# A change to a kernel

A Trainium2 kernel in raw Bass. Each change is traced through the code before it is run; then its result is given, and at the end why.

## The inputs

From the reference program:

~~~python
kernel_name = 'mk_perceiver_d1_seqx_r4_2cc050'
~~~

The reference program's inputs, by name, type and shape:

~~~text
x: float32 [128, 32, 256]
ctx_1024: float32 [128, 257, 256]
L0_xattn_w_sim: float32 [768]
L0_xattn_b_sim: float32 [1]
L0_xattn_W_qv: float32 [1024, 256]
L0_xattn_b_qv: float32 [256]
L0_attn_A: float32 [256, 16, 16]
L0_attn_Bp: float32 [256, 16]
L0_attn_Cp: float32 [256, 16]
L0_attn_Dp: float32 [256]
L0_attn_Wg: float32 [256, 256]
L0_attn_bg: float32 [256]
L0_attn_gamma: float32 [256]
L0_attn_beta: float32 [256]
L0_ffn_fast_b: float32 [16, 16]
L0_ffn_w_fc: float32 [1024, 256]
L0_ffn_w_proj: float32 [256, 1024]
L0_ffn_u: float32 [1024, 16]
L0_ffn_v: float32 [16, 256]
L0_ffn_gate: float32 []
~~~

## The kernel

This version passes the check below. Parts that the changes do not touch are left out, as marked.

~~~python
from contextlib import ExitStack
import numpy as np
import concourse.bass as bass
from concourse import mybir
F32 = mybir.dt.float32
F32R = mybir.dt.float32r
ALU = mybir.AluOpType
ACT = mybir.ActivationFunctionType
AX = mybir.AxisListType
P = 128
EPS = 1e-5
def at_least(eng, sem, count):
    if isinstance(count, int) and count <= 0:
        return
    eng.wait_ge(sem, count)
def known(eng, count):
    return count if isinstance(count, int) else eng.snap(eng.to_reg(count))
def own_waits(eng, ident_made):
    eng.wait_ge(ident_made, 2)
def perceiver_layer(nc, x, ctx, w_sim, b_sim, W_qv, b_qv, A, Bp, Cp, Dp, Wg, bg, gamma, beta,
                    fast_b, w_fc, w_proj, u, v, gate, out):
    BATCH, L, D = x.shape
    J = ctx.shape[1]
    JT = (J - 1) // P
    KD = D // P
    NB = P // L
    GROUPS = BATCH // NB
    N = A.shape[1]
    HID = w_fc.shape[0]
    MT = HID // P
    RANK = u.shape[1]
    CQ = D // NB
    CH = 4
    TOK = CH * P
    CHUNKS = GROUPS // CH
    LAG = L - 1
# ... lines 37 to 39 left out
    gated_dram = nc.dram_tensor("gated_tokens", [BATCH * L, D], F32, kind="Internal").ap()
    scan_dram = nc.dram_tensor("scan_tokens", [BATCH * L, D], F32, kind="Internal").ap()
    SHIFTS = 8
    impulse_dram = nc.dram_tensor("impulse", [D, SHIFTS, 2 * L], F32, kind="Internal").ap()
# ... lines 44 to 46 left out
        return bass.AP(tensor=vector.tensor, offset=vector.offset, ap=[[0, P]] + [list(d) for d in vector.ap])
    with ExitStack() as whole:
        def sb(name, shape, dt=F32, scope=whole):
            return scope.enter_context(nc.sbuf_tensor(name, shape, dt))
        def ps(name, scope, shape=(P, 512)):
            return scope.enter_context(nc.psum_tensor(name, list(shape), F32))
        def sem(name):
            return whole.enter_context(nc.semaphore(name))
        resid = sb("resid", [P, GROUPS, D])
        scan_x = sb("scan_x", [P, BATCH, CQ])
        toeplitz = sb("toeplitz", [P, CQ, P])
        ident = sb("ident", [P, P])
        fc_T = sb("fc_T", [P, KD, HID], F32R)
        proj_T = sb("proj_T", [P, MT, D], F32R)
        fc_scale = sb("fc_scale", [P, MT])
        proj_scale = sb("proj_scale", [P, KD])
        low_in = sb("low_in", [P, KD, P], F32R)
        low_out = sb("low_out", [P, HID], F32R)
# ... lines 65 to 73 stand in the diff
        y_stored2 = sem("y_stored2")
        y_stored3 = sem("y_stored3")
        toeplitz_loaded = sem("toeplitz_loaded")
        below = sb("below", [P, HID])
        y_second = below[:, :].rearrange("p (r d) -> p r d", r=CH)
# ... lines 79 to 93 left out
        def scales(dve, scale, width, columns, nth):
            dve.wait_ge(sums_done, nth)
            dve.tensor_scalar(scale, scale, 1.0 / width, 1e-5, ALU.mult, ALU.max).then_inc(scales_done, 1)
            dve.wait_ge(scales_done, nth)
            for i, half in enumerate((0.5, -0.5)):
                ins = dve.tensor_scalar(thresholds[:, i, columns], scale, half, None, ALU.mult)
            ins.then_inc(thresholds_done, 1)
        def ternary(dve, i, nth):
            w = fc_in[:, i, :] if i < MT else proj_in[:, i - MT, :]
            b = below[:, 0:D] if i < MT else below[:, :]
            dve.wait_ge(thresholds_done, nth)
            at_least(dve, ternary_done, i)
            dve.tensor_scalar(b, w, thresholds[:, 1, i:i + 1], None, ALU.is_lt).then_inc(below_done, 1)
# ... lines 107 to 112 stand in the diff
            free_proj = proj_in[:, :, :].rearrange("p k h -> p (k h)")
            SQUARES = KD * N * N
            states = free_fc[:, 0:KD * (L + 1) * N].rearrange("p (k l n) -> p k l n", k=KD, l=L + 1)
# ... lines 116 to 125 left out
            w1_all = sb("w1_all", [P, D], scope=s1)
            bqv_all = sb("bqv_all", [P, D], scope=s1)
            bg_all = sb("bg_all", [P, D], scope=s1)
# ... lines 129 to 132 left out
            hc = [sb(f"hc{p}", [P, D], scope=s1) for p in range(2)]
            hc_probT = [sb(f"hc_probT{p}", [P, 2, 2, P], scope=s1) for p in range(2)]
# ... lines 135 to 150 stand in the diff
            rstd1 = sb("rstd1", [P, 1], scope=s1)
# ... lines 152 to 177 left out
            gate_ps = ps("gate_ps", s1)
            consts_loaded = sem("consts_loaded")
            late_loaded = sem("late_loaded")
            states_in = sem("states_in")
# ... lines 182 to 188 stand in the diff
            wgT_ready = sem("wgT_ready")
# ... lines 190 to 228 left out
            gate_in_ready = sem("gate_in_ready")
            tanh_done = sem("tanh_done")
# ... lines 231 to 271 left out
            def _(sp):
# ... lines 273 to 297 left out
                sp.dma_start(bg_all[:, :], everywhere(bg)).then_inc(late_loaded, 16)
                sp.dma_start(beta_all[:, :], everywhere(beta)).then_inc(late_loaded, 16)
                sp.dma_start(gamma_all[:, :], everywhere(gamma)).then_inc(late_loaded, 16)
                sp.dma_start(d_sb[:, :], Dp.rearrange("(k p) -> p k", p=P),
                             allow_slow_non_contiguous=True).then_inc(late_loaded, 16)
                sp.dma_start(a_sb[:, :, :], A.rearrange("(k p) n m -> p k (n m)", p=P)).then_inc(states_in, 16)
# ... lines 304 to 316 stand in the diff
                    if inside or g + 2 < GROUPS:
                        at_least(sp, hc_ready, g + 1)
                        load_x(g + 2, p)
                        at_least(sp, attended, g + 1)
                        load_ctx(g + 2, p)
                        at_least(sp, hq_ready, g + 1)
                        load_end(g + 2, p)
                    if has_c:
                        at_least(sp, gated_ready, g - 1)
                        sp.dma_start(gated_dram[bass.ds((g - 2) * P, P), :], gated[p][:, :]
                                     ).then_inc(gated_stored[p], 16)
                for i in range(2):
                    step(i, 0, ())
# ... lines 330 to 336 stand in the diff
                        scan_load_pair(base)
                    step(base, 1, ())
# ... lines 339 to 349 left out
                def toeplitz_load(q):
                    for first in range(0, L, SHIFTS):
                        src = bass.AP(tensor=impulse_dram.tensor, offset=q * CQ * SHIFTS * 2 * L + LAG - first,
# ... lines 353 to 357 left out
                for i in range(GROUPS - 2, GROUPS, 2):
# ... lines 359 to 362 left out
                    step(i + 1, 0, ())
# ... lines 364 to 373 stand in the diff
                def turn_context(g, p, b):
                    at_least(pe, ctxT_copied, g * 4 + b - 1)
                    for c in range(KD):
                        for t in range(JT):
                            mm = pe.transpose(turn_ps[b % 2][:, (c * JT + t) * P:(c * JT + t + 1) * P],
                                              ctxn[p][:, b, t, c * P:(c + 1) * P], ident[:, :])
                    mm.then_inc(ctx_turned, 1)
                def step(base, k, _):
# ... lines 382 to 479 left out
            def _(act):
                def step(base, k, _):
# ... lines 482 to 522 left out
                    if has_a:
# ... lines 524 to 528 left out
                        act.activation(prob[p][:, :], score_ps[:, 0:J], ACT.Exp, bias=neg_max[:, 0:1],
                                       accum_out=row_sum[:, 0:1]).then_inc(exp_done, 1)
# ... lines 531 to 537 stand in the diff
                        act.activation(top_e[:, :], best[:, :], ACT.Exp, bias=neg_top[:, 0:1])
                        at_least(act, top_done, g)
                        act.activation(top_eT[:, :], bestT[:, :], ACT.Exp, bias=neg_top[:, 0:1],
# ... lines 541 to 565 left out
                def step(base, k, state_steps):
                    g, p, has_a, has_b, has_c = stages(base, k)
                    inside = not isinstance(g, int)
                    if has_a:
                        if not inside and g == 0:
                            pool.wait_ge(endsT_ready, 1)
                        at_least(pool, scored, g)
                        pool.tensor_copy(ctxT[:, :, :, J - 1],
                                         endsT[:, :, bass.ds(g * NB, NB)].rearrange("p k b -> p b k")
                                         ).then_inc(end_placed, 1)
                    if has_c:
                        at_least(pool, z_ready, g - 2)
                        inverse_deviation(rstd2[:, :], ve2[:, :], ve2_done, rstd2_done, g - 1)
                    if not inside and g == STATE_START:
                        pool.wait_ge(states_in, 16 * STATE_LOADS)
                    for s in state_steps:
                        state_product((base - STATE_START + k) * STEPS + s)
                        if s == 0:
                            break
                    if inside or g + 1 < GROUPS:
                        at_least(pool, hc_ready, g + 1)
                        inverse_deviation(rstd1[:, :], ve1[:, :], ve1_done, rstd1_done, g + 2)
                    if has_c:
                        at_least(pool, z_ready, g - 1)
                        r = resid[:, bass.ds(g - 2, 1), :].rearrange("p a d -> p (a d)")
                        pool.tensor_tensor(r, r, beta_all[:, :], ALU.add).then_inc(beta_added, 1)
                    for s in list(state_steps)[1:]:
                        state_product((base - STATE_START + k) * STEPS + s)
                    if not inside and g == 0:
                        pool.wait_ge(late_loaded, 16 * LATE)
                        add_bqv(0)
                    if inside or g + 1 < GROUPS:
                        add_bqv(g + 1)
                    if not inside and g < FIRST:
                        part = CQ // FIRST
                        pool.memset(toeplitz[:, g * part:(g + 1) * part, :], 0.0).then_inc(zeroed, 1)
# ... lines 602 to 609 left out
            def _(dve):
# ... lines 611 to 623 left out
                def normalise1(g, p, count):
# ... lines 625 to 630 left out
                    dve.tensor_scalar(hc[p][:, :], resid[:, bass.ds(g, 1), :].rearrange("p a d -> p (a d)"),
                                      mv1[:, 0:1], rstd1[:, 0:1], ALU.subtract, ALU.mult).then_inc(hc_ready, 1)
# ... lines 633 to 639 stand in the diff
                    dve.tensor_scalar(s1_b[p][:, :], s1_dot[:, :], bsim_all[:, 0:1], None, ALU.add).then_inc(s1_ready, 1)
                def state_sum(count):
                    at_least(dve, v_next_ready, count + 1)
                    at_least(dve, state_kept, count)
                    dve.tensor_reduce(v_new[:, :, :], v_next[:, :, :, :], AX.X, ALU.add).then_inc(v_new_ready, 1)
# ... lines 645 to 648 left out
                def step(base, k, state_steps):
# ... lines 650 to 710 left out
                    if has_b:
# ... lines 712 to 714 left out
                        dve.tensor_tensor(hcqT[:, :, :], hqbT[:, 0, :, :],
                                          hc_probT[o][:, 0, :, :], ALU.mult).then_inc(hcqT_ready, 1)
                    for s in list(state_steps)[:1]:
                        state_keep((base - STATE_START + k) * STEPS + s)
# ... lines 719 to 725 stand in the diff
# ... lines 726 to 729 left out
                    for s in list(state_steps)[1:]:
                        state_sum((base - STATE_START + k) * STEPS + s)
# ... lines 732 to 738 stand in the diff
# ... lines 739 to 742 left out
                        dve.tensor_scalar(pick[:, :], same_batch[:, :], top_e[:, 0:1], top_rec[:, 0:1],
                                          ALU.mult, ALU.mult).then_inc(pick_ready, 1)
# ... lines 745 to 748 left out
                def impulse_response():
# ... lines 750 to 756 left out
                    dve.scalar_tensor_tensor(out=impulse[:, :, LAG], in0=d_sb[:, :], scalar=1.0, in1=impulse[:, :, LAG],
                                             op0=ALU.add, op1=ALU.add).then_inc(imp_first, 1)
                    dve.wait_ge(imp_first, 1)
                    dve.tensor_scalar(impulse[:, :, LAG:LAG + L], impulse[:, :, LAG:LAG + L], 0.5, None, ALU.mult).then_inc(impulse_ready, 1)
                dve.wait_ge(x_loaded[0], 16)
                layer_norm1(0, 0, 0)
# ... lines 763 to 771 stand in the diff
            fbT = sb("fbT", [RANK, RANK], scope=two)
            gate_all = sb("gate_all", [P, 1], scope=two)
            u_scaled = sb("u_scaled", [P, MT, RANK], scope=two)
            u_rec = sb("u_rec", [P, MT], scope=two)
# ... lines 776 to 785 stand in the diff
            u_done = sem("u_done")
            low_product = sem("low_product")
# ... lines 788 to 791 left out
            BANK = 4
            W_LOADS = 4
            SCANS = CQ // BANK
            TURNS = 2 * MT * KD // BANK + MT // BANK
# ... lines 796 to 843 stand in the diff
                        if m % BANK == 0:
                            at_least(pe, w_copied, turn - 1)
                        mm = pe.transpose(wturn_ps[turn % 2][:, (m % BANK) * P:(m % BANK + 1) * P],
                                          fc_in[:, m, c * P:(c + 1) * P], ident[:, :])
                        if m % BANK == BANK - 1:
                            mm.then_inc(w_turned, 1)
                            turn += 1
                pe.wait_ge(ternary_done, MT + KD)
                for m in range(0, MT, 2):
                    at_least(pe, w_copied, turn - 1)
                    for i in range(2):
                        for c in range(KD):
                            mm = pe.transpose(wturn_ps[turn % 2][:, (i * KD + c) * P:(i * KD + c + 1) * P],
# ... lines 857 to 860 left out
                for m in range(MT):
                    if m % BANK == 0:
                        at_least(pe, w_copied, turn - 1)
                    mm = pe.transpose(wturn_ps[turn % 2][:, (m % BANK) * P:(m % BANK + 1) * P],
                                      u_parts[:, m, :, :, :].rearrange("p q h r -> p (q h r)"), ident[:, :])
                    if m % BANK == BANK - 1:
                        mm.then_inc(w_turned, 1)
# ... lines 868 to 877 stand in the diff
                        act.wait_ge(w_turned, turn + 1)
                        act.copy(fc_T[:, c, half * 512:(half + 1) * 512], wturn_ps[turn % 2][:, :]).then_inc(w_copied, 1)
                        turn += 1
                for m in range(0, MT, 2):
                    act.wait_ge(w_turned, turn + 1)
                    act.copy(proj_T[:, m:m + 2, :].rearrange("p m d -> p (m d)"), wturn_ps[turn % 2][:, :]).then_inc(w_copied, 1)
                    turn += 1
                for half in range(MT // BANK):
                    act.wait_ge(w_turned, turn + 1)
# ... lines 887 to 894 stand in the diff
                for i in range(MT, MT + KD):
                    ternary(dve, i, 2)
                dve.wait_ge(w_loaded, 16 * W_LOADS)
                dve.wait_ge(u_steps, 1)
                for m in range(MT):
                    ins = dve.tensor_scalar(u_scaled[:, m, :], u_in[:, m, :], u_rec[:, m:m + 1], None, ALU.mult)
# ... lines 901 to 917 left out
                for q in range(4):
                    ins = dve.tensor_copy(li[:, :, q, 0, :], c_full[:, :, :])
                ins.then_inc(c_steps, 1)
                dve.wait_ge(c_steps, 2)
                for q in range(4):
# ... lines 923 to 931 stand in the diff
            lr_parts = sb("lr_parts", [P, TOK], F32R, scope=three)
# ... lines 933 to 936 left out
# ... lines 937 to 962 stand in the diff
# ... lines 963 to 992 left out
                def step(c):
                    if has(c, -1):
                        at_least(sp, out_ready, 2 * c)
                        sp.dma_start(out_tok[bass.ds((c - 1) * TOK, TOK), :].rearrange("(r p) d -> p r d", p=P),
                                     resid[:, bass.ds((c - 1) * CH, CH), :]).then_inc(out_stored, 16)
                    if has(c, 3):
                        load_y(c + 3)
# ... lines 1000 to 1011 left out
            def _(pe):
# ... lines 1013 to 1060 left out
                def step(c):
                    for m in range(MT):
                        if has(c, 0):
                            hidden(c, m)
                        if m == BEHIND and has(c, 1):
                            turn_in(c + 1)
                        if m < BEHIND and has(c, -1):
                            project(c - 1, MT - BEHIND + m)
                        if m >= BEHIND and has(c, 0):
                            project(c, m - BEHIND)
                        if m in (4, 5) and has(c, -1):
                            turn_back(c - 1, m - 4)
                        if m == 6 and has(c, 1):
                            low_rank(c + 1)
                turn_in(0)
                low_rank(0)
# ... lines 1077 to 1089 stand in the diff
                        ins = act.copy(part_of(xn_hi, c, k), xt_ps[k][:, :])
                    ins.then_inc(xn_hi_done, 1)
                def low_rank_hi(c):
                    at_least(act, lr_summed, c + 1)
                    at_least(act, lr_done, c)
                    act.copy(lr_hi[:, :], lr_ps[:, :]).then_inc(lr_hi_done, 1)
# ... lines 1096 to 1112 left out
                def step(c):
                    for m in range(MT):
                        if has(c, 0):
                            if m == 7 and has(c, 1):
                                low_rank_hi(c + 1)
                            relu_tile(c, m)
                            if m >= 1:
                                square_hi(c, m - 1)
                        if m == 0 and has(c, -1):
                            square_hi(c - 1, MT - 1)
                        if m == BEHIND - 1 and has(c, -1):
                            result_scaled(c - 1)
# ... lines 1125 to 1151 stand in the diff
                    at_least(pool, proj_tile, tile(c, m) + 1 - MT)
                    pool.tensor_tensor(sq_lo[:, m, :], sq[m % SQ], sq_hi[:, m, :].bitcast(F32), ALU.subtract
                                       ).then_inc(sq_lo_done, 1)
# ... lines 1155 to 1234 stand in the diff
                        ins = dve.tensor_tensor(part_of(xn_lo, c, k), xt_ps[k][:, :], part_of(xn_hi, c, k).bitcast(F32),
                                                ALU.subtract)
                    ins.then_inc(xn_lo_done, 1)
# ... lines 1238 to 1247 left out
                def result(c, half):
                    at_least(dve, back_turned, 2 * c + half + 1)
                    bank = (lr_ps, back_ps)[half]
# ... lines 1251 to 1253 left out
                def step(c):
                    for m in range(MT):
# ... lines 1256 to 1286 stand in the diff
        'L0_attn_Bp', 'L0_attn_Cp', 'L0_attn_Dp', 'L0_attn_Wg', 'L0_attn_bg', 'L0_attn_gamma', 'L0_attn_beta',
# ... lines 1288 to 1304 left out
~~~

## The check

Each version is built for the chip and then run in the instruction-level simulator with its race detector on. The run must end, and the outputs must be finite and agree with the reference within bounds. A version can fail by a data race, a semaphore race, a deadlock, NaN or inf, wrong values, a read of memory that it has not written, or a refusal by the build. The simulator fills memory that was never written with NaN and refuses most reads of bytes that still belong to an earlier tile.

## Change 1, to the kernel above

~~~diff
--- before.py
+++ after.py
@@ -65,9 +65,16 @@
         minus_lo = sb("minus_lo", [P, 1])
         neg_half = sb("neg_half", [P, 4])
         gamma_all = sb("gamma_all", [P, D])
+        xn = sb("xn", [P, CH, D])
+        bn_y, bn_x = (sb(n, [P, CH, 6]) for n in ("bn_y", "bn_x"))
+        mv_y, mv_x = (sb(n, [P, CH, 2]) for n in ("mv_y", "mv_x"))
+        ve_y, ve_x = (sb(n, [P, CH]) for n in ("ve_y", "ve_x"))
+        rstd_y, rstd_x = (sb(n, [P, CH]) for n in ("rstd_y", "rstd_x"))
+        shift_y = sb("shift_y", [P, CH])
         y_in = sb("y_in", [P, CH, D])
         ident_made = sem("ident_made")
         scan_loaded = sem("scan_loaded")
+        gated_stored = [sem(f"gated_stored{p}") for p in range(2)]
         y_loaded = sem("y_loaded")
         y_second_loaded = sem("y_second_loaded")
         y_stored1 = sem("y_stored1")
@@ -107,6 +114,13 @@
             dve.wait_ge(below_done, i + 1)
             dve.scalar_tensor_tensor(out=w, in0=w, scalar=thresholds[:, 0, i:i + 1], in1=b,
                                      op0=ALU.is_gt, op1=ALU.subtract).then_inc(ternary_done, 1)
+        def scan_load(sp, first_group, groups):
+            for q in range(NB):
+                rows = gated_dram[bass.ds(first_group * P, groups * P), :]
+                src = bass.AP(tensor=rows.tensor, offset=rows.offset + q * CQ,
+                              ap=[[D, L], [L * D, groups * NB], [1, CQ]])
+                sp.dma_start(scan_x[q * L:(q + 1) * L, bass.ds(first_group * NB, groups * NB), :],
+                             src).then_inc(scan_loaded, 16)
         with ExitStack() as one:
             s1 = one
             free_fc = fc_in[:, :, :].rearrange("p m d -> p (m d)")
@@ -135,16 +149,13 @@
             hcwT = sb("hcwT", [P, KD, P], scope=s1)
             prob = [sb(f"prob{p}", [P, J], scope=s1) for p in range(2)]
             pick = sb("pick", [P, P], scope=s1)
-            hq = sb("hq", [P, D], scope=s1)
-            hb = sb("hb", [P, D], scope=s1)
             hqbT = sb("hqbT", [P, 2, KD, P], scope=s1)
             hcqT = sb("hcqT", [P, KD, P], scope=s1)
             z = sb("z", [P, D], scope=s1)
             zT = sb("zT", [P, KD, P], scope=s1)
-            gate_in = sb("gate_in", [P, D], scope=s1)
-            gate_th = sb("gate_th", [P, D], scope=s1)
+            gate_in, gate_th, dots = (y_in[:, i, :] for i in range(3))
+            hq, hb = (xn[:, i, :] for i in range(2))
             gated = [sb(f"gated{p}", [P, D], scope=s1) for p in range(2)]
-            dots = sb("dots", [P, D], scope=s1)
             bn1 = sb("bn1", [P, 6], scope=s1)
             mv1 = sb("mv1", [P, 2], scope=s1)
             ve1 = sb("ve1", [P, 1], scope=s1)
@@ -182,7 +193,6 @@
             x_loaded = [sem(f"x_loaded{p}") for p in range(2)]
             ctx_loaded = [sem(f"ctx_loaded{p}") for p in range(2)]
             end_loaded = [sem(f"end_loaded{p}") for p in range(2)]
-            gated_stored = [sem(f"gated_stored{p}") for p in range(2)]
             masks_made = sem("masks_made")
             zeroed = sem("zeroed")
             wg_turned = sem("wg_turned")
@@ -304,13 +314,6 @@
                 sp.dma_start(v_new[:, :, :], Bp.rearrange("(k p) n -> p k n", p=P)).then_inc(states_in, 16)
                 sp.dma_start(states[:, :, 0, :], Bp.rearrange("(k p) n -> p k n", p=P)).then_inc(states_in, 16)
                 sp.dma_start(c_sb[:, :, :], Cp.rearrange("(k p) n -> p k n", p=P)).then_inc(states_in, 16)
-                def scan_load(first_group, groups):
-                    for q in range(NB):
-                        rows = gated_dram[bass.ds(first_group * P, groups * P), :]
-                        src = bass.AP(tensor=rows.tensor, offset=rows.offset + q * CQ,
-                                      ap=[[D, L], [L * D, groups * NB], [1, CQ]])
-                        sp.dma_start(scan_x[q * L:(q + 1) * L, bass.ds(first_group * NB, groups * NB), :],
-                                     src).then_inc(scan_loaded, 16)
                 def step(base, k, _):
                     g, p, has_a, has_b, has_c = stages(base, k)
                     inside = not isinstance(g, int)
@@ -330,7 +333,7 @@
                 def scan_load_pair(base):
                     sp.wait_ge(gated_stored[0], base * 8 - 16)
                     sp.wait_ge(gated_stored[1], base * 8 - 16)
-                    scan_load(base - 4, 2)
+                    scan_load(sp, base - 4, 2)
                 def body(base):
                     step(base, 0, ())
                     if not isinstance(base, int) or base >= 4:
@@ -364,10 +367,11 @@
                     scan_load_pair(i + 2)
                     toeplitz_load(2)
                     toeplitz_load(3)
-                for i in range(GROUPS, GROUPS + 2):
-                    step(i, 0, ())
-                    sp.wait_ge(gated_stored[i % 2], 16 * (GROUPS // 2))
-                    scan_load(i - 2, 1)
+                step(GROUPS, 0, ())
+                sp.wait_ge(scan_loaded, 16 * NB * (GROUPS // 2 - 1))
+                sp.wait_ge(gated_stored[0], 16 * (GROUPS // 2))
+                scan_load(sp, GROUPS - 2, 1)
+                step(GROUPS + 1, 0, ())
             @block.tensor
             def _(pe):
                 pe.wait_ge(ident_made, 2)
@@ -531,7 +535,7 @@
                     if has_c:
                         at_least(act, gate_in_ready, g - 1)
                         at_least(act, gated_ready, g - 2)
-                        act.activation(gate_th[:, :], gate_in[:, :], ACT.Tanh, scale=0.5).then_inc(tanh_done, 1)
+                        act.activation(gate_th, gate_in, ACT.Tanh, scale=0.5).then_inc(tanh_done, 1)
                     if has_a:
                         at_least(act, neg_top_ready, g + 1)
                         at_least(act, pick_ready, g)
@@ -633,7 +637,7 @@
                     at_least(dve, hc_ready, count + 1)
                     if isinstance(g, int) and g == 0:
                         dve.wait_ge(consts_loaded, 16 * CONSTS)
-                    dve.tensor_tensor_reduce(out=dots[:, :], in0=hc[p][:, :], in1=w1_all[:, :], scale=1.0, scalar=0.0,
+                    dve.tensor_tensor_reduce(out=dots, in0=hc[p][:, :], in1=w1_all[:, :], scale=1.0, scalar=0.0,
                                              op0=ALU.mult, op1=ALU.add, accum_out=s1_dot[:, :]).then_inc(dot_done, 1)
                     at_least(dve, dot_done, count + 1)
                     at_least(dve, best_ready, count - 1)
@@ -719,7 +723,7 @@
                     if has_c:
                         at_least(dve, gate_summed, g - 1)
                         at_least(dve, tanh_done, g - 2)
-                        dve.tensor_tensor(gate_in[:, :], gate_ps[:, 0:D], bg_all[:, :], ALU.add).then_inc(gate_in_ready, 1)
+                        dve.tensor_tensor(gate_in, gate_ps[:, 0:D], bg_all[:, :], ALU.add).then_inc(gate_in_ready, 1)
                     if has_a:
                         at_least(dve, exp_done, g + 1)
                         at_least(dve, prob_ready, g)
@@ -732,7 +736,7 @@
                     if has_c:
                         at_least(dve, tanh_done, g - 1)
                         at_least(dve, gated_stored[p], sixteen(base, k, 4))
-                        dve.scalar_tensor_tensor(out=gated[p][:, :], in0=gate_th[:, :], scalar=1.0, in1=z[:, :],
+                        dve.scalar_tensor_tensor(out=gated[p][:, :], in0=gate_th, scalar=1.0, in1=z[:, :],
                                                  op0=ALU.add, op1=ALU.mult).then_inc(gated_ready, 1)
                     if has_a:
                         at_least(dve, top_done, g + 1)
@@ -763,9 +767,95 @@
                 normalise1(0, 0, 0)
                 dve.wait_ge(masks_made, 2)
                 software_pipeline(dve, step, impulse_response)
-                scales(dve, fc_scale[:, :], D, slice(0, MT), 1)
-                for i in range(MT):
-                    ternary(dve, i, 1)
+        bn_y_done, mv_y_done, ve_y_done, rstd_y_done = (sem(n) for n in ("bn_y_done", "mv_y_done", "ve_y_done", "rstd_y_done"))
+        bn_x_done, mv_x_done, ve_x_done, rstd_x_done = (sem(n) for n in ("bn_x_done", "mv_x_done", "ve_x_done", "rstd_x_done"))
+        shift_done = sem("shift_done")
+        centred = sem("centred")
+        yn_done = sem("yn_done")
+        gamma_done = sem("gamma_done")
+        x2_done = sem("x2_done")
+        xn_done = sem("xn_done")
+        x_turned = sem("x_turned")
+        def statistics(dve, source, count, bn, mv, ve, bn_done, mv_done, ve_done, rstd_done):
+            count = known(dve, count)
+            after = known(dve, count + 1)
+            own_waits(dve, ident_made)
+            at_least(dve, mv_done, count)
+            for r in range(CH):
+                ins = dve.bn_stats(bn[:, r, :], source(r))
+            ins.then_inc(bn_done, 1)
+            own_waits(dve, ident_made)
+            at_least(dve, bn_done, after)
+            for r in range(CH):
+                ins = dve.bn_aggr(mv[:, r, :], bn[:, r, :])
+            ins.then_inc(mv_done, 1)
+            at_least(dve, mv_done, after)
+            at_least(dve, rstd_done, count)
+            dve.tensor_scalar(ve[:, :], mv[:, :, 1], EPS, None, ALU.add).then_inc(ve_done, 1)
+        def res(c, r):
+            return resid[:, bass.ds(c * CH + r, 1), :].rearrange("p a d -> p (a d)")
+        def y_stats(dve, c):
+            y = y_in
+            if isinstance(c, int) and c == 1:
+                y = y_second
+                dve.wait_ge(y_second_loaded, 16)
+            elif isinstance(c, int) and c == 0:
+                dve.wait_ge(y_loaded, 16)
+            else:
+                at_least(dve, y_loaded, 16 * c)
+            statistics(dve, lambda r: y[:, r, :], c, bn_y, mv_y, ve_y, bn_y_done, mv_y_done, ve_y_done, rstd_y_done)
+        def shift(dve, c):
+            at_least(dve, rstd_y_done, c + 1)
+            at_least(dve, yn_done, c - 1)
+            dve.scalar_tensor_tensor(out=shift_y[:, :], in0=mv_y[:, :, 0], scalar=-1.0, in1=rstd_y[:, :],
+                                     op0=ALU.mult, op1=ALU.mult).then_inc(shift_done, 1)
+        def add_y(dve, c):
+            y = y_second if isinstance(c, int) and c == 1 else y_in
+            at_least(dve, gamma_done, c)
+            x2 = resid[:, bass.ds(c * CH, CH), :]
+            dve.tensor_tensor(x2, x2, y[:, :, :], ALU.add).then_inc(x2_done, 1)
+        def centre_first(dve):
+            for r in range(CH):
+                ins = dve.scalar_tensor_tensor(out=y_in[:, r, :], in0=y_in[:, r, :], scalar=mv_y[:, r, 0:1],
+                                               in1=gamma_all[:, :], op0=ALU.subtract, op1=ALU.mult)
+            ins.then_inc(centred, 1)
+        def add_first(dve):
+            dve.wait_ge(centred, 1)
+            dve.wait_ge(rstd_y_done, 1)
+            for r in range(CH):
+                ins = dve.scalar_tensor_tensor(out=resid[:, r, :], in0=y_in[:, r, :], scalar=rstd_y[:, r:r + 1],
+                                               in1=resid[:, r, :], op0=ALU.mult, op1=ALU.add)
+            ins.then_inc(x2_done, 1)
+        def x_stats(dve, c):
+            at_least(dve, x2_done, c + 1)
+            statistics(dve, lambda r: res(c, r), c, bn_x, mv_x, ve_x, bn_x_done, mv_x_done, ve_x_done, rstd_x_done)
+        def norm_x(dve, c):
+            at_least(dve, rstd_x_done, c + 1)
+            at_least(dve, x_turned, c)
+            for r in range(CH):
+                ins = dve.tensor_scalar(xn[:, r, :], res(c, r), mv_x[:, r, 0:1], rstd_x[:, r:r + 1],
+                                        ALU.subtract, ALU.mult)
+            ins.then_inc(xn_done, 1)
+        def norm_y(act, c):
+            y = y_second if isinstance(c, int) and c == 1 else y_in
+            at_least(act, shift_done, c)
+            for r in range(CH):
+                ins = act.activation(y[:, r, :], y[:, r, :], ACT.Identity, bias=shift_y[:, r:r + 1],
+                                     scale=rstd_y[:, r:r + 1])
+            ins.then_inc(yn_done, 1)
+        def deviation_y(pool, c):
+            at_least(pool, ve_y_done, c + 1)
+            if isinstance(c, int) and c == 1:
+                pool.wait_ge(x2_done, 1)
+            pool.tensor_tensor(rstd_y[:, :], ve_y[:, :], neg_half[:, 0:CH], ALU.pow).then_inc(rstd_y_done, 1)
+        def deviation_x(pool, c):
+            at_least(pool, ve_x_done, c + 1)
+            pool.tensor_tensor(rstd_x[:, :], ve_x[:, :], neg_half[:, 0:CH], ALU.pow).then_inc(rstd_x_done, 1)
+        def times_gamma(pool, c):
+            y = y_second if isinstance(c, int) and c == 1 else y_in
+            at_least(pool, yn_done, c)
+            pool.tensor_tensor(y[:, :, :], y[:, :, :], gamma_all[:, :].unsqueeze(1).broadcast_to([P, CH, D]),
+                               ALU.mult).then_inc(gamma_done, 1)
         with ExitStack() as two:
             u_in = sb("u_in", [P, MT, RANK], scope=two)
             v_in = sb("v_in", [RANK, D], scope=two)
@@ -776,10 +866,18 @@
             u_hi = sb("u_hi", [P, MT, RANK], F32R, scope=two)
             u_parts = sb("u_parts", [P, MT, 4, 2, RANK], scope=two)
             c_full = sb("c_full", [P, KD, RANK], scope=two)
+            EARLY = 2 * CH * NB
+            y_turned = sb("y_turned", [P, CQ // NB, P], scope=two)
+            y_early = sb("y_early", [P, EARLY, CQ], scope=two)
+            assert EARLY == L
             scan_ps = [ps(f"scan_ps{i}", two) for i in range(4)]
             wturn_ps = [ps(f"wturn_ps{i}", two) for i in range(2)]
             low_ps = ps("low_ps", two)
             w_loaded = sem("w_loaded")
+            early_scanned = sem("early_scanned")
+            early_copied = sem("early_copied")
+            early_turned = sem("early_turned")
+            early_placed = sem("early_placed")
             scanned = sem("scanned")
             scan_copied = sem("scan_copied")
             u_steps = sem("u_steps")
@@ -796,48 +894,71 @@
             block = two.enter_context(nc.Block())
             @block.sync
             def _(sp):
+                sp.wait_ge(gated_stored[1], 16 * (GROUPS // 2))
+                scan_load(sp, GROUPS - 1, 1)
                 sp.dma_start(u_in[:, :, :], u.rearrange("(m p) r -> p m r", p=P)).then_inc(w_loaded, 16)
                 sp.dma_start(v_in[:, :], v).then_inc(w_loaded, 16)
                 sp.dma_start(fbT[:, :], fast_b.rearrange("a b -> b a"),
                              allow_slow_non_contiguous=True).then_inc(w_loaded, 16)
                 sp.dma_start(gate_all[:, :], everywhere(gate)).then_inc(w_loaded, 16)
-                def store_scan(first, batches, done):
+                def store_scan(source, first, batches, done):
                     for q in range(NB):
                         dst = bass.AP(tensor=scan_dram.tensor, offset=first * L * D + q * CQ,
                                       ap=[[D, L], [L * D, batches], [1, CQ]])
-                        sp.dma_start(dst, scan_x[q * L:(q + 1) * L, first:first + batches, :]).then_inc(done, 16)
-                sp.wait_ge(scan_copied, SCANS)
-                store_scan(0, CH * NB, y_stored1)
-                store_scan(CH * NB, CH * NB, y_stored2)
+                        sp.dma_start(dst, source[q * L:(q + 1) * L, first:first + batches, :]).then_inc(done, 16)
+                sp.wait_ge(early_placed, SCANS // 4)
+                store_scan(y_early, 0, CH * NB, y_stored1)
+                store_scan(y_early, CH * NB, CH * NB, y_stored2)
                 sp.wait_ge(y_stored1, 16 * NB)
                 sp.dma_start(y_in[:, :, :], scan_dram[0:TOK, :].rearrange("(r p) d -> p r d", p=P)).then_inc(y_loaded, 16)
                 sp.wait_ge(y_stored2, 16 * NB)
                 sp.wait_ge(ternary_done, MT + KD)
                 sp.dma_start(y_second[:, :, :], scan_dram[TOK:2 * TOK, :].rearrange("(r p) d -> p r d", p=P)
                              ).then_inc(y_second_loaded, 16)
-                store_scan(2 * CH * NB, BATCH - 2 * CH * NB, y_stored3)
+                sp.wait_ge(scan_copied, SCANS)
+                store_scan(scan_x, EARLY, BATCH - EARLY, y_stored3)
             @block.gpsimd
             def _(pool):
                 pool.memset(minus_lo[0:P // 2, :], 0.0)
                 pool.memset(minus_lo[P // 2:P, :], -1.0)
+                deviation_y(pool, 0)
+                deviation_x(pool, 0)
+                deviation_y(pool, 1)
+                times_gamma(pool, 1)
             @block.tensor
             def _(pe):
                 pe.wait_ge(toeplitz_loaded, 16 * NB * (L // SHIFTS))
+                for j in range(CQ):
+                    bank, col, place = j // 16, j % 16 // 4, j % 4
+                    mm = pe.matmul(scan_ps[bank][place * L:(place + 1) * L, col * P:(col + 1) * P],
+                                   scan_x[:, 0:EARLY, j], toeplitz[:, j, :], start=True, stop=True)
+                    if j % 16 == 15:
+                        mm.then_inc(early_scanned, 1)
+                for bank in range(SCANS // 4):
+                    pe.wait_ge(early_copied, bank + 1)
+                    at_least(pe, early_placed, bank - 1)
+                    for i in range(BANK):
+                        mm = pe.transpose(wturn_ps[bank % 2][:, i * P:(i + 1) * P], y_turned[:, bank * BANK + i, :],
+                                          ident[:, :])
+                    mm.then_inc(early_turned, 1)
                 pe.wait_ge(scan_loaded, 16 * NB * (GROUPS // 2 + 1))
                 for j in range(CQ):
                     bank = j // BANK
                     if j % BANK == 0:
+                        pe.wait_ge(early_copied, min(bank, 3) + 1)
                         at_least(pe, scan_copied, bank - 3)
                     mm = pe.matmul(scan_ps[bank % 4][:, (j % BANK) * P:(j % BANK + 1) * P], toeplitz[:, j, :],
                                    scan_x[:, :, j], start=True, stop=True)
                     if j % BANK == BANK - 1:
                         mm.then_inc(scanned, 1)
-                pe.wait_ge(w_loaded, 16 * W_LOADS)
-                for c in range(KD):
-                    mm = pe.matmul(low_ps[:, c * RANK:(c + 1) * RANK], v_in[:, c * P:(c + 1) * P], fbT[:, :],
-                                   start=True, stop=True)
-                mm.then_inc(low_product, 1)
+                    if j == CQ // 2:
+                        pe.wait_ge(w_loaded, 16 * W_LOADS)
+                        for c in range(KD):
+                            low = pe.matmul(low_ps[:, c * RANK:(c + 1) * RANK], v_in[:, c * P:(c + 1) * P], fbT[:, :],
+                                           start=True, stop=True)
+                        low.then_inc(low_product, 1)
                 turn = 0
+                pe.wait_ge(early_placed, SCANS // 4)
                 pe.wait_ge(ternary_done, MT)
                 for c in range(KD):
                     for m in range(MT):
@@ -868,10 +989,19 @@
                         turn += 1
             @block.scalar
             def _(act):
+                for bank in range(SCANS // 4):
+                    act.wait_ge(early_scanned, bank + 1)
+                    act.copy(y_turned[:, bank * BANK:(bank + 1) * BANK, :],
+                             scan_ps[bank][:, :].rearrange("p (i s) -> p i s", i=BANK)).then_inc(early_copied, 1)
+                for bank in range(SCANS // 4):
+                    act.wait_ge(early_turned, bank + 1)
+                    act.copy(y_early[:, :, bank * 16:(bank + 1) * 16].rearrange("p b c -> p c b"),
+                             wturn_ps[bank % 2][:, :].rearrange("p (c b) -> p c b", c=16)).then_inc(early_placed, 1)
                 for bank in range(SCANS):
                     act.wait_ge(scanned, bank + 1)
-                    act.copy(scan_x[:, :, bank * BANK:(bank + 1) * BANK].rearrange("p b j -> p j b"),
-                             scan_ps[bank % 4][:, :].rearrange("p (j b) -> p j b", j=BANK)).then_inc(scan_copied, 1)
+                    act.copy(scan_x[:, EARLY:, bank * BANK:(bank + 1) * BANK].rearrange("p b j -> p j b"),
+                             scan_ps[bank % 4][:, :].rearrange("p (j b) -> p j b", j=BANK)[:, :, EARLY:]
+                             ).then_inc(scan_copied, 1)
                 turn = 0
                 for c in range(KD):
                     for half in range(MT // BANK):
@@ -887,8 +1017,12 @@
                     act.copy(low_out[:, half * 512:(half + 1) * 512], wturn_ps[turn % 2][:, :]).then_inc(w_copied, 1)
                     turn += 1
                 assert turn == TURNS
+                norm_y(act, 1)
             @block.vector
             def _(dve):
+                scales(dve, fc_scale[:, :], D, slice(0, MT), 1)
+                for i in range(MT):
+                    ternary(dve, i, 1)
                 magnitudes(dve, proj_scale[:, :], proj_in[:, :, :], proj_loaded)
                 scales(dve, proj_scale[:, :], HID, slice(MT, MT + KD), 2)
                 dve.reciprocal(u_rec[:, :], fc_scale[:, :]).then_inc(u_steps, 1)
@@ -923,9 +1057,16 @@
                     ins = dve.tensor_tensor(li[:, :, q, 1, :], c_full[:, :, :], li[:, :, q, 0, :].bitcast(F32), ALU.subtract)
                 ins.then_inc(c_steps, 1)
                 dve.wait_ge(c_steps, 3)
+                y_stats(dve, 0)
+                centre_first(dve)
+                add_first(dve)
+                x_stats(dve, 0)
+                y_stats(dve, 1)
+                norm_x(dve, 0)
+                shift(dve, 1)
+                add_y(dve, 1)
         early.close()
         with ExitStack() as three:
-            xn = sb("xn", [P, CH, D], scope=three)
             xn_hi = toeplitz[:, :, :].bitcast(F32R).rearrange("p (c k q) n -> p c k (q n)", c=CHUNKS, k=KD)
             xn_lo = sb("xn_lo", [P, CHUNKS, KD, TOK], F32R, scope=three)
             lr_hi = sb("lr_hi", [P, TOK], F32R, scope=three)
@@ -937,26 +1078,12 @@
             yT = tiles[:, 2 + SQ:2 + SQ + KD, :]
             sq_hi = sb("sq_hi", [P, MT, TOK], F32R, scope=three)
             sq_lo = sb("sq_lo", [P, MT, TOK], F32R, scope=three)
-            bn_y, bn_x = (sb(n, [P, CH, 6], scope=three) for n in ("bn_y", "bn_x"))
-            mv_y, mv_x = (sb(n, [P, CH, 2], scope=three) for n in ("mv_y", "mv_x"))
-            ve_y, ve_x = (sb(n, [P, CH], scope=three) for n in ("ve_y", "ve_x"))
-            rstd_y, rstd_x = (sb(n, [P, CH], scope=three) for n in ("rstd_y", "rstd_x"))
-            shift_y = sb("shift_y", [P, CH], scope=three)
             xt_ps = [ps(f"xt_ps{i}", three) for i in range(KD)]
             lr_ps = ps("lr_ps", three)
             back_ps = ps("back_ps", three)
             fc_ps = [ps(f"fc_ps{i}", three) for i in range(2)]
             proj_ps = [ps(f"proj_ps{i}", three) for i in range(KD)]
             out_stored = sem("out_stored")
-            bn_y_done, mv_y_done, ve_y_done, rstd_y_done = (sem(n) for n in ("bn_y_done", "mv_y_done", "ve_y_done", "rstd_y_done"))
-            bn_x_done, mv_x_done, ve_x_done, rstd_x_done = (sem(n) for n in ("bn_x_done", "mv_x_done", "ve_x_done", "rstd_x_done"))
-            shift_done = sem("shift_done")
-            centred = sem("centred")
-            yn_done = sem("yn_done")
-            gamma_done = sem("gamma_done")
-            x2_done = sem("x2_done")
-            xn_done = sem("xn_done")
-            x_turned = sem("x_turned")
             xn_hi_done = sem("xn_hi_done")
             xn_lo_done = sem("xn_lo_done")
             lr_summed = sem("lr_summed")
@@ -1077,13 +1204,6 @@
                 chunk_pipeline(pe, step)
             @block.scalar
             def _(act):
-                def norm_y(c):
-                    y = y_second if isinstance(c, int) and c == 1 else y_in
-                    at_least(act, shift_done, c)
-                    for r in range(CH):
-                        ins = act.activation(y[:, r, :], y[:, r, :], ACT.Identity, bias=shift_y[:, r:r + 1],
-                                             scale=rstd_y[:, r:r + 1])
-                    ins.then_inc(yn_done, 1)
                 def split_hi(c):
                     at_least(act, x_turned, c + 1)
                     for k in range(KD):
@@ -1125,27 +1245,13 @@
                         if m == BEHIND and has(c, 1):
                             split_hi(c + 1)
                         if m == 5 and has(c, 2):
-                            norm_y(c + 2)
-                norm_y(1)
+                            norm_y(act, c + 2)
                 split_hi(0)
                 low_rank_hi(0)
                 act.wait_ge(y_stored3, 16 * NB)
                 chunk_pipeline(act, step)
             @block.gpsimd
             def _(pool):
-                def deviation_y(c):
-                    at_least(pool, ve_y_done, c + 1)
-                    if isinstance(c, int) and c == 1:
-                        pool.wait_ge(x2_done, 1)
-                    pool.tensor_tensor(rstd_y[:, :], ve_y[:, :], neg_half[:, 0:CH], ALU.pow).then_inc(rstd_y_done, 1)
-                def deviation_x(c):
-                    at_least(pool, ve_x_done, c + 1)
-                    pool.tensor_tensor(rstd_x[:, :], ve_x[:, :], neg_half[:, 0:CH], ALU.pow).then_inc(rstd_x_done, 1)
-                def times_gamma(c):
-                    y = y_second if isinstance(c, int) and c == 1 else y_in
-                    at_least(pool, yn_done, c)
-                    pool.tensor_tensor(y[:, :, :], y[:, :, :], gamma_all[:, :].unsqueeze(1).broadcast_to([P, CH, D]),
-                                       ALU.mult).then_inc(gamma_done, 1)
                 def square_lo(c, m):
                     at_least(pool, sq_done, tile(c, m) + 1)
                     at_least(pool, sq_hi_done, tile(c, m) + 1)
@@ -1155,80 +1261,16 @@
                 def step(c):
                     for m in range(MT):
                         if m == 0 and has(c, 1):
-                            deviation_x(c + 1)
+                            deviation_x(pool, c + 1)
                         if m == 4 and has(c, 2):
-                            deviation_y(c + 2)
+                            deviation_y(pool, c + 2)
                         if m == 5 and has(c, 2):
-                            times_gamma(c + 2)
+                            times_gamma(pool, c + 2)
                         if has(c, 0):
                             square_lo(c, m)
-                deviation_y(0)
-                deviation_x(0)
-                deviation_y(1)
-                times_gamma(1)
                 chunk_pipeline(pool, step)
             @block.vector
             def _(dve):
-                def statistics(source, count, bn, mv, ve, bn_done, mv_done, ve_done, rstd_done):
-                    count = known(dve, count)
-                    after = known(dve, count + 1)
-                    own_waits(dve, ident_made)
-                    at_least(dve, mv_done, count)
-                    for r in range(CH):
-                        ins = dve.bn_stats(bn[:, r, :], source(r))
-                    ins.then_inc(bn_done, 1)
-                    own_waits(dve, ident_made)
-                    at_least(dve, bn_done, after)
-                    for r in range(CH):
-                        ins = dve.bn_aggr(mv[:, r, :], bn[:, r, :])
-                    ins.then_inc(mv_done, 1)
-                    at_least(dve, mv_done, after)
-                    at_least(dve, rstd_done, count)
-                    dve.tensor_scalar(ve[:, :], mv[:, :, 1], EPS, None, ALU.add).then_inc(ve_done, 1)
-                def res(c, r):
-                    return resid[:, bass.ds(c * CH + r, 1), :].rearrange("p a d -> p (a d)")
-                def y_stats(c):
-                    y = y_in
-                    if isinstance(c, int) and c == 1:
-                        y = y_second
-                        dve.wait_ge(y_second_loaded, 16)
-                    elif isinstance(c, int) and c == 0:
-                        dve.wait_ge(y_loaded, 16)
-                    else:
-                        at_least(dve, y_loaded, 16 * c)
-                    statistics(lambda r: y[:, r, :], c, bn_y, mv_y, ve_y, bn_y_done, mv_y_done, ve_y_done, rstd_y_done)
-                def shift(c):
-                    at_least(dve, rstd_y_done, c + 1)
-                    at_least(dve, yn_done, c - 1)
-                    dve.scalar_tensor_tensor(out=shift_y[:, :], in0=mv_y[:, :, 0], scalar=-1.0, in1=rstd_y[:, :],
-                                             op0=ALU.mult, op1=ALU.mult).then_inc(shift_done, 1)
-                def add_y(c):
-                    y = y_second if isinstance(c, int) and c == 1 else y_in
-                    at_least(dve, gamma_done, c)
-                    x2 = resid[:, bass.ds(c * CH, CH), :]
-                    dve.tensor_tensor(x2, x2, y[:, :, :], ALU.add).then_inc(x2_done, 1)
-                def centre_first():
-                    for r in range(CH):
-                        ins = dve.scalar_tensor_tensor(out=y_in[:, r, :], in0=y_in[:, r, :], scalar=mv_y[:, r, 0:1],
-                                                       in1=gamma_all[:, :], op0=ALU.subtract, op1=ALU.mult)
-                    ins.then_inc(centred, 1)
-                def add_first():
-                    dve.wait_ge(centred, 1)
-                    dve.wait_ge(rstd_y_done, 1)
-                    for r in range(CH):
-                        ins = dve.scalar_tensor_tensor(out=resid[:, r, :], in0=y_in[:, r, :], scalar=rstd_y[:, r:r + 1],
-                                                       in1=resid[:, r, :], op0=ALU.mult, op1=ALU.add)
-                    ins.then_inc(x2_done, 1)
-                def x_stats(c):
-                    at_least(dve, x2_done, c + 1)
-                    statistics(lambda r: res(c, r), c, bn_x, mv_x, ve_x, bn_x_done, mv_x_done, ve_x_done, rstd_x_done)
-                def norm_x(c):
-                    at_least(dve, rstd_x_done, c + 1)
-                    at_least(dve, x_turned, c)
-                    for r in range(CH):
-                        ins = dve.tensor_scalar(xn[:, r, :], res(c, r), mv_x[:, r, 0:1], rstd_x[:, r:r + 1],
-                                                ALU.subtract, ALU.mult)
-                    ins.then_inc(xn_done, 1)
                 def split_lo(c):
                     at_least(dve, xn_hi_done, c + 1)
                     for k in range(KD):
@@ -1256,31 +1298,23 @@
                         if m == 7 and has(c, 1):
                             low_rank_parts(c + 1)
                         if m == 5 and has(c, 2):
-                            shift(c + 2)
+                            shift(dve, c + 2)
                         if m == 0 and has(c, 1):
-                            x_stats(c + 1)
+                            x_stats(dve, c + 1)
                         if has(c, 0):
                             square(c, m)
                         if m == 1 and has(c, 1):
-                            norm_x(c + 1)
+                            norm_x(dve, c + 1)
                         if m == 3 and has(c, 2):
-                            y_stats(c + 2)
+                            y_stats(dve, c + 2)
                         if m == 3 and has(c, 1):
                             split_lo(c + 1)
                         if m in (5, 6) and has(c, -1):
                             result(c - 1, m - 5)
                         if m == 7 and has(c, 2):
-                            add_y(c + 2)
-                y_stats(0)
-                centre_first()
-                add_first()
-                x_stats(0)
-                y_stats(1)
-                norm_x(0)
-                shift(1)
+                            add_y(dve, c + 2)
                 split_lo(0)
                 low_rank_parts(0)
-                add_y(1)
                 dve.wait_ge(y_stored3, 16 * NB)
                 chunk_pipeline(dve, step)
 _INS = ['x', 'ctx_1024', 'L0_xattn_w_sim', 'L0_xattn_b_sim', 'L0_xattn_W_qv', 'L0_xattn_b_qv', 'L0_attn_A',
~~~

### Trace

1. The hunks, in order.
- 65, 182: `xn`, the `bn/mv/ve/rstd` tiles and `shift_y` move to `whole`; the definition of `gated_stored` moves up.
- 107, 304, 330: `scan_load` is hoisted and takes `sp`.
- 135, 531 to 732: `gate_in`, `gate_th`, `dots` become rows of `y_in`; `hq`, `hb` become rows of `xn`.
- 364: the last `scan_load` leaves block one, and a `scan_loaded` wait is added.
- 763: `scales` and `ternary` for fc leave block one; the block-three helpers and semaphores are hoisted.
- 776: `y_turned`, `y_early` and four `early_*` semaphores are new.
- 796: SP loads the last group and stores from `y_early`; Pool gains four prologue calls; PE gains early matmuls into `scan_ps` and transposes into `wturn_ps`; the `low_ps` product moves.
- 868, 887: ACT gains the early copies, narrows the `scan_x` copy and gains `norm_y(act, 1)`; DVE gains the fc ternary.
- 923: the DVE prologue moves into block two.
- 937 onward: old definitions are removed.

2. Sizes. `(i * KD + c) * P` with i < 2 fills 512 columns, so KD = 2 and D = 256. `below` as CH rows of D gives HID = 1024 and MT = 8. `assert EARLY == L` reads 8·NB = L with NB·L = 128, so NB = 4, L = 32, CQ = 64, SCANS = 16. The scan output is P wide for `scan_x[:, :, j]`, so BATCH = 128 and GROUPS = 32.

3. `scan_loaded`. The old final wait is 16·4·17 = 1088: 15 pair loads and two single loads of 64 each. The new wait of 960 equals all 15 pairs and stands on SP before the load of group 30 is issued, so only the pairs can meet it. Group 30 brings 1024, group 31 in block two 1088, which PE still awaits. The wait of 256 on `gated_stored[1]` is unchanged. The early matmuls read `scan_x[:, 0:32, j]`, groups 0 to 7, which the 960 wait covers ahead of the block boundary; the group-31 load writes batches 124 to 127, disjoint from them.

4. Are the early matmul operands legal? For j = 0 to 3: bank 0, col 0, output partitions 0, 32, 64, 96, each 32 by 128; j = 63: bank 3, col 3, place 3. K = 128, M = 32, N = 128. The Trainium skill, TensorE: Matmul & The Clock Gate, allows column tiles starting at 0, 32, 64 or 96, and says matmuls finish in program order, so the increment on j % 16 == 15 covers its bank. Every matmul has `start=True, stop=True`, so cleared bits harm nothing. The stationary operand steps by CQ elements; the Trainium skill does not say whether the builder limits that step for fp32.

5. Early layout. `y_turned[place·32 + b, 4·bank + col, s]` holds channel 16·bank + 4·col + place. The transpose of slice i puts it at column i·128 + place·32 + b, which equals c·32 + b with c = 4i + place. ACT reads `"p (c b) -> p c b", c=16` into channel 16·bank + c. The product is the sum over k of `scan_x[k,b,j]·toeplitz[k,j,s]`, the value of the main scan. All 16 slices of `y_turned` and all 64 channels of `y_early` get written.

6. PSUM order.
- `scan_ps[bank]`: ACT reads after `early_scanned`; the main scan overwrites after `early_copied`, which is 4 already at the last transpose group. For banks 4 and up, `scan_copied >= bank - 3` remains.
- `wturn_ps`: bank 2 reuses slot 0 after `early_placed >= 1`, bank 3 reuses slot 1 after 2, and the weight turns start after `early_placed >= 4`.
- `scan_x` overwrite: bank n is written after `scanned >= n + 1`, and later matmuls read other j.
- SP stores batches 0 to 31 from `y_early` after `early_placed >= 4`, and batches 32 to 127 after `scan_copied >= 16`.

7. Deadlock? DVE runs both ternary passes and the u and c steps, then `y_stats(dve, 0)` on `y_loaded`, which needs `early_placed` and `y_stored1`. `y_second_loaded` needs `ternary_done >= 10`, given earlier on DVE. ACT reaches `norm_y` after all weight copies; those need PE turns fed by DVE work that precedes the prologue. `add_y(1)` needs `gamma_done`, which needs `yn_done`, which needs `shift_done >= 1` from the previous DVE line. `low_product` comes at j = 32 with only `w_loaded` and scan waits in front. No cycle appears. The wait before the `u_parts` turns is left out.

8. Moved fc ternary. `scales(..., 1)` waits `sums_done >= 1`; the fc `magnitudes` call is left out. New neighbours: ternary 0 to 7, then proj `magnitudes`, whose body is left out. Before, the block boundary separated them. In printed lines ternary touches `fc_in`, `below[:, 0:D]` and `thresholds[:, :, i]`; the second `scales` writes columns 8 and 9 only; ternary 8 waits `ternary_done >= 8` before rewriting `below`. PE reads `fc_in` after `ternary_done >= MT`. `reciprocal` reads `fc_scale` long after `wait_ge(scales_done, 1)`. `states` aliases `fc_in` in block one, and the boundary now precedes the ternary write.

9. Aliases. `y_in` rows 0 to 2 and `xn` rows 0 and 1 are [128, 256] fp32 like the removed tiles, disjoint and used in block one only. Their next writers are the block-two DMA into `y_in` and `norm_x(dve, 0)`. The uses of `hq` and `hb` are left out.

10. Prologue neighbours on DVE.
- `centre_first` reads `mv_y` after `at_least(dve, mv_done, after)`.
- `y_stats(1)` rewrites `mv_y`: `x_stats(0)` has passed `x2_done >= 1`, behind `centred`.
- `deviation_y(1)` waits `x2_done >= 1` before rewriting `rstd_y`.
- `add_y(dve, 1)` writes `resid` groups 4 to 7, which nothing else in block two touches. It reads `y_second` after `gamma_done >= 1`.
- Pool's two memsets write `minus_lo`, not `neg_half`.
- Block three keeps the counts: `x_stats(1)` needs `x2_done >= 2`, which `add_y(1)` supplies. The waits removed with the prologue travel inside the helpers.

11. Space. `whole` grows by 4096 bytes for `xn` plus about 340. Block one drops five tiles of 1024, a net fall near 700. Block two adds 8192 + 8192 + about 4400, some 20.3 KiB per partition. Among the printed tiles there: `resid` 32, `scan_x` 32, `toeplitz` 32, `fc_T` 8, `proj_T` 8, `low_out` 4, `below` 4, `y_in` 4, `fc_in` 8, `proj_in` 8, together about 140 KiB before the growth; block three fits `xn_lo` of 32 KiB with `sq_hi` and `sq_lo` of 16 each over the same tiles less `fc_in` and `proj_in`, so block two has room. PSUM stays at seven banks. Four semaphores are added; the total cannot be formed.

12. Weighing. No printed line shows an unordered access, a cycle or a wrong index. The riskiest new access is the reuse of `wturn_ps` and `scan_ps` by the early scan, closed by `at_least(pe, early_placed, bank - 1)`, `pe.wait_ge(early_placed, SCANS // 4)` and the `early_copied` waits. Open risks, all possible only: a build refusal over the column-tiled fp32 matmuls or the semaphore count, then a same-engine race between the fc ternary and the unprinted `magnitudes`. The forecast is a pass.

Verdict before the run: it passes the check (chance of passing: 62 in 100).

### Result

The version failed with a data race.

~~~text
RaceCondition: Serialization hazard (Pool instruction with Q7 core 0 writing SBUF partitions 64-79 then Pool instruction with Q7 core 4 writing SBUF partitions 64-79): the earlier instruction is Pool instruction #212 and engine Pool is only synchronized with Pool instructions through #210 when the current instruction issues; two Q7 cores both reading, or both writing, the same 16 SBUF partitions at the same time can corrupt data and hang the Pool engine (seen on trn2 hardware). Make the Pool engine wait for the earlier instruction's completion before it issues the current one.
Earlier instruction:
I-3116 :  PL Memset out=[dt.float32@minus_lo_set+64:[[1, 64], [1, 1]]] mode=Const constant=3212836864 
Current instruction:
I-3118 :  PL TensorTensor wait:S[ve_y_done]>=1 out=[dt.float32@rstd_y_set:[[4, 128], [1, 4]]] in=[dt.float32@ve_y_set:[[4, 128], [1, 4]], dt.float32@neg_half_set:[[4, 128], [1, 4]]] op=AluOpType.pow  update:S[rstd_y_done]++1
~~~

## Trying a fix

The earlier instruction is `pool.memset(minus_lo[P // 2:P, :], -1.0)`. Its operand starts at partition 64, and Q7 cores are counted from there, so core 0 writes partitions 64-79. The current instruction is the `ALU.pow` of `deviation_y(pool, 0)`. Its output `rstd_y` starts at partition 0, so core 4 writes 64-79. Its wait on `ve_y_done` orders it after Vector work, not after memset #212; Pool is known complete only through #210. The change set this off by placing `deviation_y(pool, 0)` behind the memsets in block two; formerly a block boundary separated them. A repair must make Pool wait for the second memset's completion. One wait there also covers the later prologue calls; reordering would only move the hazard. No other printed Pool operand starts off partition 0.

~~~diff
--- before.py
+++ after.py
@@ -875,4 +875,5 @@
             low_ps = ps("low_ps", two)
             w_loaded = sem("w_loaded")
+            minus_made = sem("minus_made")
             early_scanned = sem("early_scanned")
             early_copied = sem("early_copied")
@@ -921,5 +922,6 @@
             def _(pool):
                 pool.memset(minus_lo[0:P // 2, :], 0.0)
-                pool.memset(minus_lo[P // 2:P, :], -1.0)
+                pool.memset(minus_lo[P // 2:P, :], -1.0).then_inc(minus_made, 1)
+                pool.wait_ge(minus_made, 1)
                 deviation_y(pool, 0)
                 deviation_x(pool, 0)
~~~

The increment fires when the second memset completes, and the wait stands before `deviation_y(pool, 0)`, so core 4 cannot overlap core 0 on partitions 64-79. The wait depends on nothing but Pool's own memsets, so it adds no cycle. The patch costs one more semaphore, whose total cannot be formed from the printed lines. The larger risk is a second fault later in the moved prologue or in block three, which this stop would have hidden. A pass is likely. Chance of passing: 84 in 100.

The patched version passed the check.

The pass confirms the added order and shows no second fault in the check; the patched version was not run on a chip. The patch cures the fault, giving up only the overlap of the second memset with what follows on Pool. "A repair must make Pool wait" is too strong as worded: a block boundary between the two instructions orders them too, as in the passing kernel.

## Why change 1 failed

Two Q7 cores must not both read, or both write, the same 16 SBUF partitions at once; the message states this rule, and here the two writes go to different tensors. The Trainium skill, GPSIMD Engine Reference, says consecutive Pool instructions are no barrier between cores. In the passing kernel the memsets ended Pool's part of the block, so the block boundary protected the pair.

The message reports corruption and hangs on trn2; this kernel was not run on a chip.

The trace in hindsight. Step 10 missed the fault. Its sentence "Pool's two memsets write `minus_lo`, not `neg_half`" is true, but it compared tensors only, and only against an input, and left out which Q7 core serves which partitions. The printed block showed a memset starting at `P // 2`, with no increment, directly ahead of a 128-partition write.

The same step says "The waits removed with the prologue travel inside the helpers." That omits the block boundary, which had also ordered these lines and did not travel. Step 12's "No printed line shows an unordered access" is therefore false.

The counts 960, 1024, 1088, 140 KiB and seven banks recount correctly.

The risks ranked in step 12 were the column-tiled matmuls, the semaphore count, and the ternary beside `magnitudes`. All three stand in the patched version, which has one semaphore more and passed the check.

To carry over. When a change moves Pool instructions across a block boundary to sit behind another Pool instruction, compare the start partitions and ranges of their operands as well as their tensors, reads against reads and writes against writes. Cores are counted from the start partition, so overlapping ranges with the same start put the same core on the same partitions. A write that starts at partition 64 followed by a 128-partition write that starts at partition 0 must be ordered after the first one's completion, for instance by a wait on its semaphore, by an explicit drain or by a block boundary, and a wait on another engine's semaphore does not by itself supply it.
